# A change to a kernel

A Trainium2 kernel in raw Bass. Each change is traced through the code before it is run; then its result is given, and at the end why.

## The inputs

The reference program's inputs, by name, type and shape:

~~~text
x: float32 [2, 1024, 256]
ctx_1024: float32 [2, 77, 256]
mask_BxS2_bk0: bool [2, 77]
g_xattn: float32 [1]
g_ffn: float32 [1]
L0_xattn_W: float32 [256, 256]
L0_xattn_b: float32 [256]
L0_ffn_w_router: float32 [256, 8]
L0_ffn_fc1_w: float32 [8, 256, 512]
L0_ffn_fc2_w: float32 [8, 256, 256]
L0_ffn_gate_w: float32 [256, 512]
L0_ffn_up_w: float32 [256, 512]
L0_ffn_down_w: float32 [512, 256]
~~~

## The kernel

This version passes the check below. Parts that the changes do not touch are left out, as marked.

~~~python
import concourse.bass as bass
from concourse import mybir
from contextlib import ExitStack
# ... lines 4 to 9 stand in the diff
ACT = mybir.ActivationFunctionType
X = mybir.AxisListType.X
P = 128
B, S, D = 2, 1024, 256
J = 77
E, I = 8, 256
F = 512
TOK = B * S
NT = TOK // P
TB = S // P
NG = 8
GT = NT // NG
GN = GT * P
K = D // P
FC = F // P
NS = 4
SN = TOK // NS
ST = SN // P
UNITS = NS * FC
# ... lines 29 to 34 stand in the diff
EPS = 1e-5
SCH = 6
WCH = 3 * E
CHUNKS = SCH + WCH
SLOTS = 4
LOADS = 8
SMALL = 2 + K + K * E
NH = 2
HT = NT // NH
IN_A = 7
HELD = 2
U0 = UNITS - HELD
MID = tuple(IN_A + 2 * i for i in range(5))
LAST = tuple(range(CHUNKS - 3, CHUNKS))
# ... lines 49 to 55 stand in the diff
    parts_v = parts.rearrange("(k g p t) d -> k g p t d", k=2, g=NS, t=ST)
    with ExitStack() as ctx:
        here = [16640]
        def at_byte(name, shape, dt, byte):
            return nc.alloc_sbuf_tensor_at(name, shape, dt, offset=byte)
        def sb(name, shape, dt=F32):
# ... lines 62 to 68 stand in the diff
        def sem(name):
            return ctx.enter_context(nc.semaphore(name))
        ew_hi_at = here[0]
        ew_hi = sb("ew_hi", [P, WCH, 512], F32R)
        ew_lo_at = here[0]
        ew_lo = sb("ew_lo", [P, WCH, 512], F32R)
        sw_at = here[0]
        sw_hi = sb("sw_hi", [P, SCH, 512], F32R)
# ... lines 77 to 83 stand in the diff
        ht_lo = sb("ht_lo", [P, K, TOK], F32R)
        act = sb("act", [P, 2, 512])
        act_hi_at = here[0]
        act_hi = sb("act_hi", [P, 2, 512], F32R)
        act_lo_at = here[0]
        act_lo = sb("act_lo", [P, 2, 512], F32R)
        sw_raw = at_byte("sw_raw", [P, SCH, 512], F32, sw_at + SCH * 2048)
        ew_raw = at_byte("ew_raw", [P, WCH, 512], F32, ew_lo_at)
        a1 = ew_hi_at + 12 * 2048
        xn = [at_byte(f"xn{i}", [P, GT, D], F32, a1 + 2048 * i) for i in range(2)]
        xt_hi = [at_byte(f"xt_hi{i}", [P, K, GN], F32R, a1 + 4096 + 2048 * i) for i in range(2)]
        xt_lo = [at_byte(f"xt_lo{i}", [P, K, GN], F32R, act_lo_at + 2048 * i) for i in range(2)]
        xp = [at_byte(f"xp{i}", [P, K, GN], F32, a1 + 8192 + 2048 * i) for i in range(2)]
        wt = at_byte("wt", [P, K, D], F32, a1 + 12288)
        wt_hi = at_byte("wt_hi", [P, K, D], F32R, act_hi_at)
        wt_lo = at_byte("wt_lo", [P, K, D], F32R, act_hi_at + 2048)
        y_raw = at_byte("y_raw", [J, B, D], F32, a1 + 14336)
        y_lo = at_byte("y_lo", [J, B, D], F32R, a1 + 14336)
        y_hi = at_byte("y_hi", [J, B, D], F32R, ew_hi_at + 6 * 2048)
        yT = at_byte("yT", [P, K, B * J], F32, a1 + 16384)
        yp = at_byte("yp", [P, K, B * J], F32, a1 + 17664)
        a2 = a1 + 18944
        s_in = [at_byte(f"s_in{i}", [P, GT, J], F32, a2 + 640 * i) for i in range(2)]
        eT_hi = [at_byte(f"eT_hi{i}", [J, GN], F32R, a2 + 1280 + 1024 * i) for i in range(2)]
        eT_lo = [at_byte(f"eT_lo{i}", [J, GN], F32R, ew_hi_at + 7 * 2048 + 1024 * i) for i in range(2)]
        mbias = at_byte("mbias", [P, B, J], F32, a2 + 3328)
        mrow = at_byte("mrow", [P, B, J], U8, a2 + 3968)
        a3 = ew_hi_at + 8 * 2048
        lgx = at_byte("lgx", [P, HT, 2 * E], F32, a3)
        lg = at_byte("lg", [P, HT, E], F32, a3 + 512)
        qa = at_byte("qa", [P, HT, E], F32, a3 + 768)
        oh = at_byte("oh", [P, 2, HT, E], F32, a3 + 1024)
        place = at_byte("place", [P, HT, E], F32, a3 + 1536)
        q = at_byte("q", [P, 2, HT, E], F32, a3 + 1792)
        cmp9 = at_byte("cmp9", [P, N_TILES, E + 1], F32, a3 + 4096)
        cmp9b = at_byte("cmp9b", [P, N_TILES, E + 1], F32, a3 + 4096 + 1408)
        m_xt_hi = at_byte("m_xt_hi", [P, 2, D], F32R, ht_hi_at)
        m_xt_lo = at_byte("m_xt_lo", [P, 2, D], F32R, ht_hi_at + 2048)
# ... lines 122 to 124 left out
        ident = sb("ident", [P, P])
        ones = sb("ones", [P, P], BF16)
        before = sb("before", [P, P], BF16)
# ... lines 128 to 135 left out
        mv1 = sb("mv1", [P, NT, 2])
        nm1 = sb("nm1", [P, NT])
        ve1 = sb("ve1", [P, NT])
        rs1 = sb("rs1", [P, NT])
        st2 = sb("st2", [P, NT, 6])
        mv2 = sb("mv2", [P, NT, 2])
        nm2 = sb("nm2", [P, NT])
        ve2 = sb("ve2", [P, NT])
        rs2 = sb("rs2", [P, NT])
        nb2 = sb("nb2", [P, NT])
        s_max = sb("s_max", [P, NT])
        s_sum = sb("s_sum", [P, NT])
        s_inv = sb("s_inv", [P, NT])
        pick = sb("pick", [P, NT, E], BF16)
        mx = sb("mx", [P, 2, NT])
        idx = sb("idx", [P, 2, NT])
        wsm = sb("wsm", [P, 4, NT])
        slotf = sb("slotf", [P, 2, HT])
        slot = sb("slot", [P, NH, 2, HT], I32)
        e_m8 = sb("e_m8", [P, E])
        e_reg = sb("e_reg", [P, E])
        tix = sb("tix", [P, N_TILES])
# ... lines 158 to 165 left out
        t_exp = sb("t_exp", [P, N_TILES])
        t_expm = sb("t_expm", [P, N_TILES])
        t_w = sb("t_w", [P, N_TILES], I32)
        t_off = sb("t_off", [P, N_TILES], I32)
        t_offf = sb("t_offf", [P, N_TILES])
# ... lines 171 to 194 stand in the diff
        def after(eng, name, value):
            if not (isinstance(value, int) and value <= 0):
                eng.wait_ge(s[name], value)
        def bc_mid(ap, n):
            return ap.unsqueeze(1).broadcast_to([ap.shape[0], n, ap.shape[1]])
        def bc_last(ap, n):
            return ap.unsqueeze(2).broadcast_to([ap.shape[0], ap.shape[1], n])
        def at(t3, i):
            return t3[:, bass.ds(i, 1), :].rearrange("p a d -> p (a d)")
# ... lines 204 to 214 left out
        def cut_lo(eng, i):
            after(eng, "chunk_h", i + 1)
            raw_, hi_, lo_ = chunk_bufs(i)
            eng.tensor_tensor(out=lo_, in0=raw_, in1=hi_.bitcast(F32), op=ALU.subtract)\
# ... lines 219 to 221 left out
        def _(sp):
            def load_x(g):
                b, t = g // (NG // B), GT * (g % (NG // B))
                sp.dma_start(acc[:, GT * g:GT * g + GT, :], x_v[b, :, t:t + GT, :]).then_inc(x_in[g], 16)
            sp.dma_start(acc[0:P // 2, 0:GT, :], x_v[0, 0:P // 2, 0:GT, :]).then_inc(x_in[0], 16)
            load_x(1)
            sp.dma_start(sm[:], small).then_inc(small_in, 16)
            sp.dma_start(mrow[:], mask).then_inc(mask_in, 16)
            sp.wait_ge(x_in[0], 32)
            for g in range(2, NG):
                load_x(g)
            for i in range(0, CHUNKS, 2):
                c = ORDER[i]
# ... lines 235 to 253 stand in the diff
                     for p in range(SLOTS)]
                for p in range(SLOTS):
                    sp.wait_ge(part_out[p], n[p])
                for g in range(NS):
                    if g >= 2:
                        sp.wait_ge(landed[g - 2], 16)
                    sp.dma_start(buf[:, ST * g:ST * g + ST, :], parts_v[part, g])\
                        .then_inc(landed[g], 16)
            for g in range(NS - 1):
                after(sp, "done", g + 1)
                b, t = g // (NS // B), ST * (g % (NS // B))
                sp.dma_start(out_v[b, :, t:t + ST, :], acc[:, ST * g:ST * g + ST, :]).then_inc(s["outs"], 16)
            after(sp, "dn_added", TOK // P)
            sp.dma_start(out_v[B - 1, :, TB - 2:TB, :], acc[:, NT - 2:NT, :]).then_inc(s["outs"], 16)
            for p in range(SLOTS):
                sp.wait_ge(part_out[p], 16 * ((N_TILES + SLOTS - 1 - p) // SLOTS))
            after(sp, "outs", 16 * (NS + 1))
        @block.gpsimd
        def _(pool):
            pool.memset(ident[:], 0.0).then_inc(s["const_i"], 1)
            pool.memset(half[:], -0.5).then_inc(s["const_m"], 1)
            pool.wait_ge(s["const_i"], 1)
            pool.affine_select(out=ident[:], in_=ident[:], compare_op=ALU.not_equal, fill=1.0, base=0,
                               pattern=[[-1, P]], channel_multiplier=1).then_inc(s["const_i"], 1)
            pool.wait_ge(s["const_m"], 1)
            pre = {"1": 0, "2": 0}
            def rstd(which, sl, ve, mv, nm, rs):
                n = sl.stop - sl.start
                pool.tensor_scalar(ve[:, sl], mv[:, sl, 1], EPS, None, ALU.add).then_inc(s["pre" + which], 1)
                pool.tensor_scalar(nm[:, sl], mv[:, sl, 0], -1.0, None, ALU.mult).then_inc(s["pre" + which], 1)
# ... lines 284 to 289 left out
            def norm_first(g):
                after(pool, "rstd1", g + 1)
                after(pool, "xt_ps", g - 1)
                for j in range(GT):
                    i = GT * g + j
                    pool.tensor_scalar(xn[g % 2][:, j, :], acc[:, i, :], nm1[:, i:i + 1], rs1[:, i:i + 1],
                                       ALU.add, ALU.mult).then_inc(s["xn_ready"], 1)
            def rstd_second(g):
                pool.wait_ge(s["mean2"], g + 1)
                sl = slice(GT * g, GT * g + GT)
                rstd("2", sl, ve2, mv2, nm2, rs2).then_inc(s["pow2"], 1)
                pool.wait_ge(s["pow2"], g + 1)
                pool.tensor_tensor(out=nb2[:, sl], in0=nm2[:, sl], in1=rs2[:, sl], op=ALU.mult).then_inc(s["rstd2"], 1)
# ... lines 303 to 312 left out
            def constants():
                pool.wait_ge(s["const_c"], 1)
                pool.affine_select(out=before[:], in_=ones[:], compare_op=ALU.is_gt, fill=0.0, base=0,
                                   pattern=[[1, P]], channel_multiplier=-1).then_inc(s["const_c"], 1)
                for t_, step_, n_, base_, by_row in ((e_m8, 1, E, -E, 0), (e_reg, REGION, E, 0, 0),
                                                     (tix, 1, N_TILES, 0, 0), (e9, 1, E + 1, 0, 0),
# ... lines 319 to 325 stand in the diff
                pool.memset(pad_rows[:, D + 1:ROW], 0.0).then_inc(s["const_r"], 3)
            def weight_fields(h):
                sl = slice(HT * h, HT * h + HT)
                after(pool, "tg_half", 2)
                after(pool, "w_tanh", h + 1)
                pool.tensor_scalar(hrows[:, sl, D + 2], wsm[:, 3, sl], tgh[:, 0:1], tgh[:, 0:1], ALU.mult, ALU.add)\
                    .then_inc(s["fields"], 1)
                pool.tensor_scalar(hrows[:, sl, D + 3], wsm[:, 3, sl], tgh[:, 1:2], None, ALU.mult)\
# ... lines 334 to 349 stand in the diff
                if t + 2 < NG:
                    norm_first(t + 2)
                if 0 <= t - 2:
                    rstd_second(t - 2)
# ... lines 354 to 371 left out
            scatter(0, 12, 2 * HT)
# ... lines 373 to 378 left out
            scatter(1, 11, 2 * HT)
            for i in LAST:
                cut_lo(pool, i)
            for t in range(N_TILES):
                after(pool, "dst_f", t + 1)
                after(pool, "y_sb", t + 1)
# ... lines 385 to 389 left out
        def _(a):
            a.dma_start(acc[P // 2:P, 0:GT, :], x_v[0, P // 2:P, 0:GT, :]).then_inc(x_in[0], 16)
# ... lines 392 to 394 left out
            def hi(out_, in_, name):
                return a.activation(out_, in_, ACT.Identity).then_inc(s[name], 1)
# ... lines 397 to 405 left out
            hi(wr[:, :, 0:E], wr_raw, "wr_h")
            a.wait_ge(wt_in, 16)
            hi(wt_hi[:], wt[:], "wt_h")
            def cut_context():
                a.wait_ge(y_in, 16)
                after(a, "tanh_g", 1)
                a.activation(y_hi[:], y_raw[:], ACT.Identity, scale=tg[0:J, 0:1]).then_inc(s["y_h"], 1)
            def context_relu():
                after(a, "yp_ps", 1)
                for o in range(K):
                    a.activation(yp[:, o, :], bank[5][:, o * B * J:(o + 1) * B * J], ACT.Relu, bias=bcol[:, o:o + 1])\
                        .then_inc(s["yp_r"], 1)
            def copy_xt(g):
                after(a, "xt_ps", g + 1)
                after(a, "xp_ps", K * (g - 1))
                hi(xt_hi[g % 2][:].rearrange("p k n -> p (k n)"), bank[0][:], "xt_h")
            def project_relu(g):
                after(a, "sc_ps", g - 1)
                for o in range(K):
                    after(a, "xp_ps", K * g + o + 1)
                    a.activation(xp[g % 2][:, o, :], BP[o][:, 0:GN], ACT.Relu, bias=bcol[:, o:o + 1])\
                        .then_inc(s["xp"], 1)
            def softmax_exp(g):
                after(a, "sc_max", g + 1)
                for j in range(GT):
                    i = GT * g + j
                    a.activation(s_in[g % 2][:, j, :], s_in[g % 2][:, j, :], ACT.Exp, bias=s_max[:, i:i + 1],
                                 accum_out=s_sum[:, i:i + 1]).then_inc(s["sc_exp"], 1)
            def copy_eT(g):
                after(a, "eT_ps", g + 1)
                after(a, "mt_ps", g - 1)
                hi(eT_hi[g % 2][:], bank[3][0:J, 0:GN], "eT_h")
            def norm_second(g):
# ... lines 439 to 446 stand in the diff
            def silu(n):
                after(a, "gate_ps", n + 1)
                after(a, "act_l", n - 1)
                a.activation(act[:, n % 2, :], GU[n % 2][0][:], ACT.Silu).then_inc(s["sil"], 1)
            def silu_hi(n):
                after(a, "prod", n + 1)
                after(a, "dn_ps", n - 1)
                hi(act_hi[:, n % 2, :], act[:, n % 2, :], "act_h")
            def weight_tanh(h):
                sl = slice(HT * h, HT * h + HT)
# ... lines 457 to 462 left out
            for t in range(NG):
# ... lines 464 to 471 left out
                    copy_eT(t - 1)
                if t == 3:
                    norm_second(0)
                if 4 <= t < NG - 1:
# ... lines 476 to 481 stand in the diff
            norm_second(NG - 3)
            softmax_exp(NG - 1)
# ... lines 484 to 500 stand in the diff
                    weight_tanh(1)
                silu(n)
                more = 3 if n < 6 else 2
                for j in range(i, i + more):
                    cut_hi(j)
# ... lines 506 to 514 stand in the diff
                a.activation(act[:, p, 0:I], M_H[p][:, 0:I], ACT.Silu).then_inc(s["m_sil"], 1)
            def m_a(t, p):
                after(a, "aT_ps", t + 1)
                after(a, "y2_ps", t - 1)
                hi(act_hi[:, p, 0:I], M_A[:, 0:I], "aT_h")
            def m_y(t, p):
                after(a, "y2_ps", t + 1)
                after(a, "w_f", t + 1)
                if t >= SLOTS:
                    a.wait_ge(part_out[t % SLOTS], 16 * (t // SLOTS))
# ... lines 525 to 532 stand in the diff
            m_x(2, 0)
            m_silu(1, 1)
            after(a, "dn_ps", U0)
            m_a(0, 0)
            m_x(3, 1)
            for t in range(2, N_TILES):
                m_silu(t, t % 2)
                m_a(t - 1, 1 - t % 2)
                if t + 2 < N_TILES:
                    m_x(t + 2, t % 2)
                m_y(t - 2, t % 2)
            m_a(N_TILES - 1, (N_TILES - 1) % 2)
            for t in (N_TILES - 2, N_TILES - 1):
                m_y(t, t % 2)
            after(a, "aT_ps", N_TILES)
            silu(U0)
            silu_hi(U0)
            for n in range(U0 + 1, UNITS):
                silu(n)
                silu_hi(n)
            after(a, "dn_added", TOK // P - 2)
            a.dma_start(out_v[B - 1, :, TB - ST:TB - 2, :], acc[:, NT - ST:NT - 2, :]).then_inc(s["outs"], 16)
        @block.vector
        def _(v):
            TT, TS, STT = v.tensor_tensor, v.tensor_scalar, v.scalar_tensor_tensor
            def lo(out_, in_, hi_, name):
                return TT(out_, in_, hi_.bitcast(F32), ALU.subtract).then_inc(s[name], 1)
            def stats_first(g):
                v.wait_ge(x_in[g], 16 if g else 32)
                for j in range(GT):
                    v.bn_stats(st1[:, GT * g + j, :], acc[:, GT * g + j, :]).then_inc(s["stats1"], 1)
# ... lines 564 to 567 left out
            def softmax_in(g):
                after(v, "sc_ps", g + 1)
                after(v, "eT_ps", g - 1)
                TT(s_in[g % 2][:], bank[2][:, 0:GT * J].rearrange("p (t j) -> p t j", t=GT),
                   bc_mid(mbias[:, batch_of(g), :], GT), ALU.add).then_inc(s["sc_in"], 1)
                after(v, "sc_in", g + 1)
                v.tensor_reduce(s_max[:, GT * g:GT * g + GT], s_in[g % 2][:], X, ALU.max, negate=True)\
                    .then_inc(s["sc_max"], 1)
            def softmax_out(g):
                sl = slice(GT * g, GT * g + GT)
                after(v, "sc_exp", GT * (g + 1))
                v.reciprocal(s_inv[:, sl], s_sum[:, sl]).then_inc(s["s_inv"], 1)
            def residual(g):
                after(v, "mt_ps", g + 1)
                after(v, "s_inv", g + 1)
                for j in range(GT):
                    i = GT * g + j
                    STT(out=acc[:, i, :], in0=bank[4][:, j * D:j * D + D], scalar=s_inv[:, i:i + 1], in1=acc[:, i, :],
                        op0=ALU.mult, op1=ALU.add).then_inc(s["resid"], 1)
            def stats_second(g):
                for j in range(GT):
                    after(v, "resid", GT * g + j + 1)
                    v.bn_stats(st2[:, GT * g + j, :], acc[:, GT * g + j, :]).then_inc(s["stats2"], 1)
                after(v, "stats2", GT * g + GT)
                for j in range(GT):
                    ins = v.bn_aggr(mv2[:, GT * g + j, :], st2[:, GT * g + j, :])
                ins.then_inc(s["mean2"], 1)
            def turn_x(g):
                after(v, "xt_h", g + 1)
                lo(xt_lo[g % 2][:].rearrange("p k n -> p (k n)"), bank[0][:],
                   xt_hi[g % 2][:].rearrange("p k n -> p (k n)"), "xt_l")
# ... lines 599 to 604 stand in the diff
                lo(ht_lo[:, :, sl], bank[5][:].rearrange("p (k n) -> p k n", k=K), ht_hi[:, :, sl], "ht_l")
            def product(n):
                after(v, "sil", n + 1)
                after(v, "up_ps", n + 1)
                if n // FC < NS - 1:
                    TT(act[:, n % 2, :], act[:, n % 2, :], GU[n % 2][1][:], ALU.mult).then_inc(s["prod"], 1)
                else:
                    STT(out=act[:, n % 2, :], in0=act[:, n % 2, :], scalar=tg[:, 1:2], in1=GU[n % 2][1][:],
                        op0=ALU.mult, op1=ALU.mult).then_inc(s["prod"], 1)
            def product_lo(n):
                after(v, "act_h", n + 1)
                after(v, "dn_ps", n - 1)
                lo(act_lo[:, n % 2, :], act[:, n % 2, :], act_hi[:, n % 2, :], "act_l")
            def add_down(g):
                after(v, "dn_ps", FC * g + FC if g < NS - 1 else 0)
                for j in range(ST):
                    i = ST * g + j
                    down_ = BD[g][j // 2][:, (j % 2) * D:(j % 2) * D + D]
                    if g < NS - 1:
                        STT(out=acc[:, i, :], in0=down_, scalar=tg[:, 1:2], in1=acc[:, i, :],
                            op0=ALU.mult, op1=ALU.add).then_inc(s["dn_added"], 1)
                    else:
                        after(v, "last_ps", j // 2 + 1)
                        TT(acc[:, i, :], acc[:, i, :], down_, ALU.add).then_inc(s["dn_added"], 1)
            v.wait_ge(x_in[0], 32)
            for j in range(GT):
                v.bn_stats(st1[:, j, :], acc[:, j, :]).then_inc(s["stats1"], 1)
# ... lines 632 to 634 left out
                TS(ve1[:, j:j + 1], mv1[:, j, 1:2], EPS, None, ALU.add).then_inc(s["var_first"], 1)
# ... lines 636 to 647 left out
            TS(mbias[:], mrow[:], -BIG, None, ALU.mult).then_inc(s["mask_b"], 1)
# ... lines 649 to 651 left out
            TS(tgh[:, 0:1], tg[:, 1:2], 0.5, None, ALU.mult).then_inc(s["tg_half"], 1)
            TS(tgh[:, 1:2], tg[:, 1:2], -1.0 / TOK, None, ALU.mult).then_inc(s["tg_half"], 1)
# ... lines 654 to 674 left out
            def second_choice(h):
# ... lines 676 to 678 left out
                TT(pick[:, sl, :], oh[:, 0], oh[:, 1], ALU.add).then_inc(s["picked"], 1)
            def weigh(h):
                sl = slice(HT * h, HT * h + HT)
                after(v, "picked", h + 1)
                TT(wsm[:, 0, sl], idx[:, 0, sl], idx[:, 1, sl], ALU.is_lt).then_inc(s["wts"], 1)
                TT(wsm[:, 1, sl], mx[:, 0, sl], mx[:, 1, sl], ALU.subtract).then_inc(s["wts"], 1)
                TT(hrows[:, sl, D + 1], idx[:, 0, sl], idx[:, 1, sl], ALU.min).then_inc(s["low_expert"], 1)
# ... lines 686 to 688 left out
            def slots(h, ps):
                after(v, "rank_ps", h + 1)
                rk = ps[:, 0:HT * E].rearrange("p (t e) -> p t e", e=E)
                TT(place[:], rk, bc_mid(e_reg[:], HT), ALU.add).then_inc(s["placed"], 1)
# ... lines 693 to 705 left out
            for t in range(1, NG):
# ... lines 707 to 713 left out
                if t == 1:
                    after(v, "y_h", 1)
                    STT(out=y_lo[:], in0=y_raw[:], scalar=tg[0:J, 0:1], in1=y_hi[:].bitcast(F32), op0=ALU.mult,
                        op1=ALU.subtract).then_inc(s["y_l"], 1)
# ... lines 718 to 727 left out
                    first_choice(0)
                turn_e(t - 1)
                if 3 <= t < NG - 1:
                    turn_x(t + 1)
                if t == 3:
# ... lines 733 to 738 stand in the diff
            residual(NG - 2)
# ... lines 740 to 746 stand in the diff
            residual(NG - 1)
            stats_second(NG - 1)
            product_lo(0)
# ... lines 750 to 763 stand in the diff
            cut_later(4)
            slots(1, bank[5])
            v.tensor_copy(cnt[:], bank[5][:, HT * E:(HT + 1) * E]).then_inc(s["tb"], 1)
            product_lo(4)
            product(5)
            add_down(0)
            cut_later(5)
            product_lo(5)
# ... lines 772 to 774 left out
            then(TS(cnti[:, 1, :], cnt[:], float(P - 1), None, ALU.add), "tb")
            then(TS(cnti[:, 2, :], cnti[:, 1, :], 7, None, ALU.arith_shift_right), "tb")
            then(v.tensor_copy(cum[:, 0, :], cnti[:, 2, :]), "tb")
            product(6)
            for i, d in enumerate((1, 2, 4)):
                v.tensor_copy(cum[:, i + 1, 0:d], cum[:, i, 0:d]).then_inc(s["tb"], 1)
                n["tb"] += 1
                then(TT(cum[:, i + 1, d:E], cum[:, i, d:E], cum[:, i, 0:E - d], ALU.add), "tb")
            for k in range(2):
                TS(turns_f[:, k, :], down3[:], cum[:, 3, E - 2 + k:E - 1 + k], None, ALU.add).then_inc(s["tb"], 1)
            n["tb"] += 2
            product_lo(6)
# ... lines 787 to 789 left out
            TS(turns_n[:], turns_i[:], 2, 4, ALU.arith_shift_right, ALU.logical_shift_left).then_inc(s["tiles_known"], 1)
            then(TT(cmp9[:, :, 0:E], bc_mid(cum[:, 3, :], N_TILES), bc_last(tix[:], E), ALU.is_le), "tb")
            then(v.tensor_reduce(t_exp[:], cmp9[:, :, 0:E], X, ALU.add), "tb")
            TS(t_w[:], t_exp[:], float(E - 1), None, ALU.min).then_inc(s["tiles_known"], 1)
            TS(t_expm[:], t_exp[:], -float(E), None, ALU.add).then_inc(s["t_expm"], 1)
            then(TT(cum[:, 4, :], cum[:, 3, :], cum[:, 0, :], ALU.subtract), "tb")
            product(7)
            then(STT(out=cum[:, 2, :], in0=cum[:, 4, :], scalar=-float(P), in1=e_reg[:], op0=ALU.mult, op1=ALU.add), "tb")
            v.memset(cmp9b[:, :, E], float(PAD_ROW)).then_inc(s["tb"], 1)
            n["tb"] += 1
            then(STT(out=cmp9b[:, :, 0:E], in0=bc_last(tix[:], E), scalar=float(P), in1=bc_mid(cum[:, 2, :], N_TILES),
                     op0=ALU.mult, op1=ALU.add), "tb")
            product_lo(7)
            cut_later(7)
            then(TT(cmp9[:], bc_mid(e9[:], N_TILES), bc_last(t_exp[:], E + 1), ALU.is_equal), "tb")
            then(TT(cmp9b[:], cmp9b[:], cmp9[:], ALU.mult), "tb")
            then(v.tensor_reduce(t_offf[:], cmp9b[:], X, ALU.add), "tb")
            v.tensor_copy(t_off[:], t_offf[:]).then_inc(s["tiles_known"], 1)
            for u in range(8, U0 - 1):
                product(u)
                if u % FC == 1:
                    add_down(u // FC - 1)
# ... lines 812 to 829 stand in the diff
            def m_a(t, p):
# ... lines 831 to 838 stand in the diff
            m_x(2, 0)
            add_down(NS - 2)
            m_prod(1, 1)
            m_a(0, 0)
# ... lines 843 to 845 left out
            for t in range(2, N_TILES):
                m_prod(t, t % 2)
                m_a(t - 1, 1 - t % 2)
                if t + 2 < N_TILES:
                    m_x(t + 2, t % 2)
                    m_dst(t + 2)
            m_a(N_TILES - 1, (N_TILES - 1) % 2)
            def add_low(g):
                sl = slice(ST * g, ST * g + ST)
                v.wait_ge(low_in[g], 16)
                after(v, "dn_added", ST * min(g + 1, NS - 1))
                TT(acc[:, sl, :], acc[:, sl, :], low_buf[:, sl, :], ALU.add).then_inc(s["low_added"], 1)
            def add_high(g):
                sl = slice(ST * g, ST * g + ST)
                v.wait_ge(high_in[g], 16)
                after(v, "low_added", g + 1)
                TT(acc[:, sl, :], acc[:, sl, :], high_buf[:, sl, :], ALU.add).then_inc(s["done"], 1)
# ... lines 863 to 865 left out
            product(U0)
            add_low(3)
            product_lo(U0)
            product(U0 + 1)
            add_high(0)
            product_lo(U0 + 1)
# ... lines 872 to 877 left out
        def _(pe):
# ... lines 879 to 897 left out
            def turn_x(g):
# ... lines 899 to 906 left out
                ins.then_inc(s["xt_ps"], 1)
            def project(g):
# ... lines 909 to 911 left out
                for i, (w_, x_) in enumerate(((wt_hi, xt_hi), (wt_lo, xt_hi), (wt_hi, xt_lo))):
                    if i == 2:
                        after(pe, "xt_l", g + 1)
                    for o in range(K):
# ... lines 916 to 918 left out
                        if i == 2:
                            ins.then_inc(s["xp_ps"], 1)
            def scores(g):
                after(pe, "xp", K * (g + 1))
                after(pe, "yp_r", K)
                after(pe, "sc_in", g)
                b = batch_of(g)
                for j in range(GT):
                    for k in range(K):
                        ins = pe.matmul(bank[2][:, j * J:(j + 1) * J], xp[g % 2][:, k, j * P:j * P + P],
                                        yp[:, k, b * J:(b + 1) * J], start=k == 0, stop=k == K - 1)
                ins.then_inc(s["sc_ps"], 1)
            def turn_e(g):
                after(pe, "sc_exp", GT * (g + 1))
                after(pe, "eT_l", g)
                for j in range(GT):
                    ins = pe.transpose(bank[3][0:J, j * P:(j + 1) * P], s_in[g % 2][:, j, :], ident[:])
                ins.then_inc(s["eT_ps"], 1)
            def matched(g):
                after(pe, "y_l", 1)
                after(pe, "eT_l", g + 1)
                after(pe, "resid", GT * g)
                b = batch_of(g)
                for j in range(GT):
                    ins = mm3(bank[4][:, j * D:j * D + D],
                              lambda k: both(eT_hi[g % 2], eT_lo[g % 2], full_, slice(j * P, j * P + P)),
                              lambda k: both(y_hi, y_lo, full_, b, full_), 1)
                ins.then_inc(s["mt_ps"], 1)
            def turn_h(g):
                after(pe, "h_ready", GT * (g + 1))
                after(pe, "yp_r", K)
                after(pe, "ht_l", g)
# ... lines 951 to 957 stand in the diff
                for j in range(GT):
                    i = GT * g + j
                    at_ = i * 2 * E
                    for k in range(K):
                        pe.matmul(bank[6][:, at_:at_ + 2 * E], ht_hi[:, k, i * P:(i + 1) * P], wr[:, k, :],
                                  start=k == 0, stop=False, skip_group_check=True)
                        ins = pe.matmul(bank[6][:, at_:at_ + E], ht_lo[:, k, i * P:(i + 1) * P], wr[:, k, 0:E],
                                        start=False, stop=k == K - 1, skip_group_check=True)
                ins.then_inc(s["lg_ps"], 1)
            def rank_in_tile(h, ps):
                here_ = HT * h
                pe.matmul(ps[:, 0:HT * E], before[:], pick[:, here_:here_ + HT, :].rearrange("p t e -> p (t e)"),
                          start=True, stop=False, skip_group_check=True)
            def rank_past(h, ps, j):
                t0, t1 = max(0, j + 1 - HT * h), HT + 1 if h == NH - 1 else HT
                return pe.matmul(ps[:, t0 * E:t1 * E].rearrange("p (t e) -> p t e", e=E), ones[:],
                                 bc_mid(pick[:, j, :], t1 - t0), start=False, stop=t1 == t0 + 1, skip_group_check=True)
            def rank_first(ps):
                after(pe, "picked", 1)
                rank_in_tile(0, ps)
                for j in range(HT - 1):
                    ins = rank_past(0, ps, j)
                ins.then_inc(s["rank_ps"], 1)
            def shared_in(ps, n, c, name):
                g, f = n // FC, n % FC
                mm3(ps[:], lambda k: both(sw_hi, sw_lo, full_, c + k, slice(f * P, f * P + P)),
                    lambda k: both(ht_hi, ht_lo, full_, k, slice(g * SN, (g + 1) * SN)), K).then_inc(s[name], 1)
            def gate(n):
                after(pe, "ht_l", (SN // GN) * (n // FC + 1))
# ... lines 987 to 1048 left out
            def add_high():
                pe.wait_ge(high_in[NS - 1], 16)
# ... lines 1051 to 1088 left out
            rank_first(bank[7])
# ... lines 1090 to 1092 left out
            after(pe, "eT_l", NG)
# ... lines 1094 to 1099 left out
            after(pe, "resid", NT)
            after(pe, "placed", 1)
            down(0)
            router(NG - 2)
            turn_h(NG - 1)
            down(1)
            router(NG - 1)
# ... lines 1107 to 1125 stand in the diff
                    lambda k: weights(e, k, 0, 512), K).then_inc(s["h1_ps"], 1)
            def m_turn_a(t, p):
                after(pe, "m_prod", t + 1)
                after(pe, "aT_l", t)
                for k in range(K):
                    ins = pe.transpose(M_A[:, k * P:(k + 1) * P], act[:, p, k * P:(k + 1) * P], ident[:])
                ins.then_inc(s["aT_ps"], 1)
            def m_down(t, p, e):
                after(pe, "aT_l", t + 1)
                after(pe, "y_sb", t - 1)
                mm3(M_Y[p][:, 0:D], lambda k: both(act_hi, act_lo, full_, p, slice(k * P, k * P + P)),
                    lambda k: weights(e, 2, k * D, k * D + D), K).then_inc(s["y2_ps"], 1)
            after(pe, "slots", NH)
# ... lines 1139 to 1168 stand in the diff
                    e.append(expert_of(t + 1))
                    m_up(t + 1, 1 - p, e[t + 1])
            m_turn_a(N_TILES - 1, (N_TILES - 1) % 2)
            for t in (N_TILES - 2, N_TILES - 1):
                m_down(t, t % 2, e[t])
            after(pe, "aT_l", N_TILES)
            gate_up(U0)
            after(pe, "m_prod", N_TILES)
            gate_up(U0 + 1)
            down(U0)
            down(U0 + 1)
# ... lines 1180 to 1212 left out
~~~

## The check

Each version is built for the chip and then run in the instruction-level simulator with its race detector on. The run must end, and the outputs must be finite and agree with the reference within bounds. A version can fail by a data race, a semaphore race, a deadlock, NaN or inf, wrong values, a read of memory that it has not written, or a refusal by the build. The simulator fills memory that was never written with NaN and refuses most reads of bytes that still belong to an earlier tile.

## Change 1, to the kernel above

~~~diff
--- before.py
+++ after.py
@@ -4,6 +4,7 @@
 F32 = mybir.dt.float32
 F32R = mybir.dt.float32r
 BF16 = mybir.dt.bfloat16
+F16 = mybir.dt.float16
 I32 = mybir.dt.int32
 U8 = mybir.dt.uint8
 ALU = mybir.AluOpType
@@ -29,6 +30,7 @@
 REGION = TOK + P
 PAD_ROW = E * REGION
 ROW = D + 4
+UP = 2048.0
 N_TILES = (2 * TOK + E * (P - 1)) // P
 NOWHERE = 1.0e6
 BIG = 1.0e30
@@ -49,7 +51,7 @@
 LATER = {3: 1, 4: 1, 5: 1, 6: 1, 7: 1, 8: 1, 9: 2, 10: 2, 11: 2, 12: 3}
 ORDER = list(range(SCH + 8)) + list(range(SCH + 12, CHUNKS)) + list(range(SCH + 8, SCH + 12))
 def build(nc, x, ctx_t, ctx_in, mask, small, W_t, chunks, out):
-    rows = nc.dram_tensor("rows", [PAD_ROW + P, ROW], F32).ap()
+    rows = nc.dram_tensor("rows", [PAD_ROW + P, 2 * ROW], F16).ap()
     parts = nc.dram_tensor("parts", [2 * TOK, D], F32).ap()
     x_v = x.rearrange("b (p t) d -> b p t d", t=TB)
     out_v = out.rearrange("b (p t) d -> b p t d", t=TB)
@@ -62,7 +64,7 @@
             n = 1
             for d in shape[1:]:
                 n *= d
-            n *= 2 if dt is BF16 else 1 if dt is U8 else 4
+            n *= 2 if dt in (BF16, F16) else 1 if dt is U8 else 4
             h = at_byte(name, shape, dt, here[0])
             here[0] += (n + 31) // 32 * 32
             return h
@@ -77,7 +79,10 @@
         sw_lo = sb("sw_lo", [P, SCH, 512], F32R)
         acc = sb("acc", [P, NT, D])
         hrows_at = here[0]
-        hrows = sb("hrows", [P, NT, ROW])
+        hrows = sb("hrows", [P, NT + GT, ROW])
+        hparts = at_byte("hparts", [P, NT + GT, 2 * ROW], F16, hrows_at)
+        xt16 = at_byte("xt16", [P, LOADS, 2 * K, P], F16, hrows_at)
+        xinfo = at_byte("xinfo", [P, LOADS, 4], F32, hrows_at + LOADS * 1024)
         ht_hi_at = here[0]
         ht_hi = sb("ht_hi", [P, K, TOK], F32R)
         ht_lo_at = here[0]
@@ -171,24 +176,27 @@
         dst_tmp = sb("dst_tmp", [P, N_TILES])
         dst = sb("dst", [P, N_TILES], I32)
         w_t = sb("w_t", [P, N_TILES])
+        pad_at = here[0]
         pad_rows = sb("pad_rows", [P, ROW])
+        pad_parts = at_byte("pad_parts", [P, 2 * ROW], F16, pad_at)
         assert here[0] <= 229376, here[0]
         bank = [ctx.enter_context(nc.psum_tensor(f"bank{i}", [P, 512], F32)) for i in range(8)]
         GU = ((bank[0], bank[1]), (bank[2], bank[3]))
         BD = ((bank[4], bank[7]), (bank[5], bank[6]), (bank[4], bank[7]), (bank[5], bank[6]))
         BP = (bank[1], bank[7])
-        M_H, M_Y, M_A, M_X = (bank[2], bank[3]), (bank[4], bank[7]), bank[1], bank[0]
+        M_H, M_Y, M_A = (bank[2], bank[3]), (bank[4], bank[7]), bank[1]
         names = """const_i const_c const_r const_m stats1 mean1 mean_first var_first rstd_first pre1 rstd1 xn_first xn_ready yp_ps yp_r tanh_g tg_half mask_b wr_h wr_l
-            xt_ps xt_h xt_l wt_h wt_l y_h y_l xp_ps xp sc_ps sc_in sc_max sc_exp eT_ps eT_h eT_l mt_ps s_inv resid stats2 mean2 pre2 pow2 rstd2 h_ready
+            xt_ps xt_h xt_l wt_h wt_l y_h y_l xp_ps xp sc_ps sc_in sc_max sc_exp eT_ps eT_h eT_l mt_ps s_inv resid stats2 mean2 pre2 pow2 rstd2 h_ready h_hi h_lo
             hT_ps ht_h ht_l lg_ps lg_read rt picked rank_ps placed wts low_expert w_sign w_tanh fields slots t_expm scattered pads tb tiles_known
             chunk_h chunk_lp chunk_lv gate_ps up_ps sil prod act_h act_l dn_ps dn_added
-            xT_ps xT_h xT_l h1_ps m_sil m_prod aT_ps aT_h aT_l y2_ps y_sb dst_t dst_f w_f
+            xT_h xT_l h1_ps m_sil m_prod aT_ps aT_h aT_l y2_ps y_sb dst_t dst_f w_f
             low_added done last_ps outs""".split()
         s = {n: sem(n) for n in names}
         x_in = [sem(f"x_in{g}") for g in range(NG)]
         small_in, wt_in, yT_in, y_in, mask_in = (sem(n) for n in ("small_in", "wt_in", "yT_in", "y_in", "mask_in"))
         chunk_in = [sem(f"chunk_in{i}") for i in range(CHUNKS // 2)]
         tile_in = [sem(f"tile_in{i}") for i in range(LOADS)]
+        info_in = [sem(f"info_in{i}") for i in range(LOADS)]
         part_out = [sem(f"part_out{i}") for i in range(SLOTS)]
         low_in = [sem(f"low_in{g}") for g in range(NS)]
         high_in = [sem(f"high_in{g}") for g in range(NS)]
@@ -235,19 +243,23 @@
                 to = sw_raw[:, c:c + 2, :] if c < SCH else ew_raw[:, c - SCH:c - SCH + 2, :]
                 sp.dma_start(to, chunks[c:c + 2].rearrange("c p n -> p c n")).then_inc(chunk_in[i // 2], 16)
             after(sp, "const_r", 6)
-            sp.dma_start(rows[PAD_ROW:PAD_ROW + P, :], pad_rows[:]).then_inc(s["pads"], 16)
+            sp.dma_start(rows[PAD_ROW:PAD_ROW + P, :], pad_parts[:]).then_inc(s["pads"], 16)
             after(sp, "tb", 2)
             for e in range(E):
                 c = sp.value_load(cnti[0:1, 0, e:e + 1], min_val=0, max_val=TOK)
-                sp.dma_start(rows[bass.ds(c + e * REGION, P), :], pad_rows[:]).then_inc(s["pads"], 16)
+                sp.dma_start(rows[bass.ds(c + e * REGION, P), :], pad_parts[:]).then_inc(s["pads"], 16)
             after(sp, "pads", 16 * (E + 1))
             after(sp, "scattered", 16 * 2 * NT)
             after(sp, "tiles_known", 3)
             for t in range(N_TILES):
-                after(sp, "xT_ps", t - LOADS + 1)
+                after(sp, "xT_h", t - LOADS + 1)
+                after(sp, "xT_l", t - LOADS + 1)
                 after(sp, "w_f", t - LOADS + 1)
                 off = sp.value_load(t_off[0:1, t:t + 1], min_val=0, max_val=PAD_ROW)
-                sp.dma_start(hrows[:, t % LOADS, :], rows[bass.ds(off, P), :]).then_inc(tile_in[t % LOADS], 16)
+                sp.dma_start_transpose(xt16[:, t % LOADS], rows[bass.ds(off, P), 0:2 * D])\
+                    .then_inc(tile_in[t % LOADS], 16)
+                sp.dma_start(xinfo[:, t % LOADS, :].bitcast(F16), rows[bass.ds(off, P), 2 * D:2 * ROW])\
+                    .then_inc(info_in[t % LOADS], 16)
             for part, landed, buf in ((0, low_in, low_buf), (1, high_in, high_buf)):
                 least = (TOK if part == 0 else 2 * TOK) // P // SLOTS
                 n = [sp.value_load(turns_n[0:1, part, p:p + 1], min_val=16 * least, max_val=16 * N_TILES)
@@ -319,7 +331,7 @@
                                                      (down3, -1, SLOTS, SLOTS - 1, 0)):
                     pool.iota(t_[:], pattern=[[step_, n_]], base=base_, channel_multiplier=by_row,
                               allow_small_or_imprecise_dtypes=True).then_inc(s["const_c"], 1)
-                pool.iota(hrows[:, :, D].rearrange("p (g t) -> p g t", g=NS), pattern=[[SN, NS], [1, ST]], base=0,
+                pool.iota(hrows[:, 0:NT, D].rearrange("p (g t) -> p g t", g=NS), pattern=[[SN, NS], [1, ST]], base=0,
                           channel_multiplier=ST, allow_small_or_imprecise_dtypes=True).then_inc(s["const_r"], 1)
                 pool.memset(pad_rows[:, 0:D], 0.0).then_inc(s["const_r"], 1)
                 pool.memset(pad_rows[:, D:D + 1], NOWHERE).then_inc(s["const_r"], 1)
@@ -334,16 +346,16 @@
                     .then_inc(s["fields"], 1)
             def scatter(h, n0, n1):
                 if n0 == 0:
-                    after(pool, "h_ready", HT * (h + 1))
                     after(pool, "fields", 2 * (h + 1))
                     after(pool, "low_expert", h + 1)
                     after(pool, "const_r", 6)
                     after(pool, "slots", h + 1)
                 for n in range(n0, n1):
                     k, i = n % 2, n // 2
+                    after(pool, "h_lo", (HT * h + i) // GT + 1)
                     pool.indirect_dma_start(
                         out=rows, out_offset=bass.IndirectOffsetOnAxis(ap=slot[:, h, k, i:i + 1], axis=0),
-                        in_=hrows[:, HT * h + i, :], in_offset=None, bounds_check=PAD_ROW - 1, oob_is_err=False,
+                        in_=hparts[:, HT * h + i, :], in_offset=None, bounds_check=PAD_ROW - 1, oob_is_err=False,
                     ).then_inc(s["scattered"], 16)
             done = 0
             for t in range(NG):
@@ -439,8 +451,15 @@
                 after(a, "rstd2", g + 1)
                 for j in range(GT):
                     i = GT * g + j
-                    a.activation(hrows[:, i, 0:D], acc[:, i, :], ACT.Identity, bias=nb2[:, i:i + 1],
+                    a.activation(hrows[:, i + GT, 0:D], acc[:, i, :], ACT.Identity, bias=nb2[:, i:i + 1],
                                  scale=rs2[:, i:i + 1]).then_inc(s["h_ready"], 1)
+            def high_part(g):
+                after(a, "h_ready", GT * (g + 1))
+                after(a, "hT_ps", g)
+                after(a, "h_lo", g)
+                i = GT * g
+                a.activation(hparts[:, i:i + GT, 0:D], hrows[:, i + GT:i + 2 * GT, 0:D], ACT.Identity, scale=UP)\
+                    .then_inc(s["h_hi"], 1)
             def turn_h(g):
                 after(a, "hT_ps", g + 1)
                 hi(ht_hi[:, :, g * GN:(g + 1) * GN], bank[5][:].rearrange("p (k n) -> p k n", k=K), "ht_h")
@@ -476,6 +495,8 @@
                     copy_xt(t + 1)
                 if 4 <= t:
                     norm_second(t - 3)
+                if 5 <= t:
+                    high_part(t - 5)
                 for i in range(done, done + chunks_at(t)):
                     cut_hi(i)
                 done += chunks_at(t)
@@ -484,17 +505,22 @@
             turn_h(NG - 4)
             copy_eT(NG - 1)
             weight_tanh(0)
+            high_part(3)
             silu(0)
             turn_h(NG - 3)
+            high_part(4)
             norm_second(NG - 2)
             silu(1)
             silu_hi(0)
             turn_h(NG - 2)
             silu_hi(1)
+            high_part(5)
             norm_second(NG - 1)
             silu(2)
             turn_h(NG - 1)
             silu_hi(2)
+            high_part(6)
+            high_part(7)
             i = IN_A
             for n in range(3, U0 - 1):
                 if n == 5:
@@ -506,9 +532,10 @@
                 i += more
                 silu_hi(n)
             def m_x(t, p):
-                after(a, "xT_ps", t + 1)
+                a.wait_ge(tile_in[t % LOADS], 16 * (t // LOADS + 1))
                 after(a, "h1_ps", t - 1)
-                hi(m_xt_hi[:, p, :], M_X[:, 0:D], "xT_h")
+                a.activation(m_xt_hi[:, p, :].rearrange("p (k n) -> p k n", k=K), xt16[:, t % LOADS, 0:K, :],
+                             ACT.Identity, scale=1.0 / UP).then_inc(s["xT_h"], 1)
             def m_silu(t, p):
                 after(a, "h1_ps", t + 1)
                 after(a, "aT_ps", t - 1)
@@ -525,8 +552,8 @@
                 a.activation(y_out[:, t % SLOTS, :], M_Y[p][:, 0:D], ACT.Identity, scale=w_t[:, t:t + 1])\
                     .then_inc(s["y_sb"], 1)
             silu(U0 - 1)
+            silu_hi(U0 - 1)
             m_x(0, 0)
-            silu_hi(U0 - 1)
             m_x(1, 1)
             after(a, "act_l", U0)
             m_silu(0, 0)
@@ -599,6 +626,11 @@
             def turn_e(g):
                 after(v, "eT_h", g + 1)
                 lo(eT_lo[g % 2][:], bank[3][0:J, 0:GN], eT_hi[g % 2][:], "eT_l")
+            def low_part(g):
+                after(v, "h_hi", g + 1)
+                i = GT * g
+                STT(out=hparts[:, i:i + GT, D:2 * D], in0=hrows[:, i + GT:i + 2 * GT, 0:D], scalar=UP,
+                    in1=hparts[:, i:i + GT, 0:D], op0=ALU.mult, op1=ALU.subtract).then_inc(s["h_lo"], 1)
             def turn_h(g):
                 after(v, "ht_h", g + 1)
                 sl = slice(g * GN, (g + 1) * GN)
@@ -733,6 +765,8 @@
                     stats_first(6)
                 if t == 4:
                     stats_first(7)
+                if 6 <= t:
+                    low_part(t - 6)
             softmax_in(NG - 1)
             second_choice(0)
             weigh(0)
@@ -740,7 +774,9 @@
             turn_h(NG - 4)
             turn_e(NG - 1)
             slots(0, bank[7])
+            low_part(2)
             turn_h(NG - 3)
+            low_part(3)
             stats_second(NG - 2)
             softmax_out(NG - 1)
             product(0)
@@ -750,14 +786,18 @@
             product(1)
             turn_h(NG - 2)
             product_lo(1)
+            low_part(4)
             product(2)
             turn_h(NG - 1)
             product_lo(2)
+            low_part(5)
             read_logits(1)
             first_choice(1)
             product(3)
             second_choice(1)
             product_lo(3)
+            low_part(6)
+            low_part(7)
             cut_later(3)
             weigh(1)
             product(4)
@@ -812,18 +852,20 @@
                 cut_later(u)
                 product_lo(u)
             def m_x(t, p):
-                after(v, "xT_h", t + 1)
-                lo(m_xt_lo[:, p, :], M_X[:, 0:D], m_xt_hi[:, p, :], "xT_l")
+                v.wait_ge(tile_in[t % LOADS], 16 * (t // LOADS + 1))
+                after(v, "h1_ps", t - 1)
+                TS(m_xt_lo[:, p, :].rearrange("p (k n) -> p k n", k=K), xt16[:, t % LOADS, K:2 * K, :], 1.0 / UP,
+                   None, ALU.mult).then_inc(s["xT_l"], 1)
             def m_dst(t):
                 i = t % LOADS
-                v.wait_ge(tile_in[i], 16 * (t // LOADS + 1))
+                v.wait_ge(info_in[i], 16 * (t // LOADS + 1))
                 after(v, "t_expm", 1)
-                TS(dst_tmp[:, t:t + 1], hrows[:, i, D + 1:D + 2], t_expm[:, t:t + 1], float(TOK),
+                TS(dst_tmp[:, t:t + 1], xinfo[:, i, 1:2], t_expm[:, t:t + 1], float(TOK),
                    ALU.not_equal, ALU.mult).then_inc(s["dst_t"], 1)
                 after(v, "dst_t", t + 1)
-                TT(dst[:, t:t + 1], dst_tmp[:, t:t + 1], hrows[:, i, D:D + 1], ALU.add).then_inc(s["dst_f"], 1)
-                STT(out=w_t[:, t:t + 1], in0=dst_tmp[:, t:t + 1], scalar=hrows[:, i, D + 3:D + 4],
-                    in1=hrows[:, i, D + 2:D + 3], op0=ALU.mult, op1=ALU.add).then_inc(s["w_f"], 1)
+                TT(dst[:, t:t + 1], dst_tmp[:, t:t + 1], xinfo[:, i, 0:1], ALU.add).then_inc(s["dst_f"], 1)
+                STT(out=w_t[:, t:t + 1], in0=dst_tmp[:, t:t + 1], scalar=xinfo[:, i, 3:4],
+                    in1=xinfo[:, i, 2:3], op0=ALU.mult, op1=ALU.add).then_inc(s["w_f"], 1)
             def m_prod(t, p):
                 after(v, "m_sil", t + 1)
                 TT(act[:, p, 0:I], act[:, p, 0:I], M_H[p][:, I:2 * I], ALU.mult).then_inc(s["m_prod"], 1)
@@ -831,8 +873,8 @@
                 after(v, "aT_h", t + 1)
                 lo(act_lo[:, p, 0:I], M_A[:, 0:I], act_hi[:, p, 0:I], "aT_l")
             product(U0 - 1)
+            product_lo(U0 - 1)
             m_x(0, 0)
-            product_lo(U0 - 1)
             m_x(1, 1)
             m_dst(0)
             m_prod(0, 0)
@@ -951,7 +993,7 @@
                 for k in range(K):
                     for j in range(GT):
                         ins = pe.transpose(bank[5][:, k * GN + j * P:k * GN + j * P + P],
-                                           hrows[:, GT * g + j, k * P:(k + 1) * P], ident[:])
+                                           hrows[:, GT * g + GT + j, k * P:(k + 1) * P], ident[:])
                 ins.then_inc(s["hT_ps"], 1)
             def router(g):
                 after(pe, "ht_l", g + 1)
@@ -1107,19 +1149,13 @@
             gate_up(3)
             for n in range(4, U0 - 1):
                 gate_up_down(n, n - 2)
-            def m_turn_x(t, p):
-                i = t % LOADS
-                pe.wait_ge(tile_in[i], 16 * (t // LOADS + 1))
-                after(pe, "xT_l", t)
-                for k in range(K):
-                    ins = pe.transpose(M_X[:, k * P:(k + 1) * P], hrows[:, i, k * P:(k + 1) * P], ident[:])
-                ins.then_inc(s["xT_ps"], 1)
             def expert_of(t):
                 return nc.values_load(t_w[0:1, bass.ds(t, 1)], engines=(mybir.EngineType.PE,), min_val=0,
                                       max_val=E - 1, skip_runtime_bounds_check_because="t_w is held to 0..E-1")
             def weights(e, c, lo_, hi_):
                 return tuple(at(w, 3 * e + c)[:, lo_:hi_] for w in (ew_hi, ew_lo))
             def m_up(t, p, e):
+                after(pe, "xT_h", t + 1)
                 after(pe, "xT_l", t + 1)
                 after(pe, "m_prod", t - 1)
                 mm3(M_H[p][:], lambda k: both(m_xt_hi, m_xt_lo, full_, p, slice(k * P, k * P + P)),
@@ -1139,30 +1175,23 @@
             after(pe, "tb", 1)
             gate_up(U0 - 1)
             down(U0 - 3)
-            after(pe, "sil", U0 - 1)
-            m_turn_x(0, 0)
             down(U0 - 2)
-            m_turn_x(1, 1)
             after(pe, "chunk_lp", IN_A + len(MID + LAST))
             after(pe, "chunk_lv", CHUNKS - IN_A - len(MID + LAST))
             after(pe, "sil", U0)
             after(pe, "tiles_known", 3)
             e = [expert_of(0)]
             m_up(0, 0, e[0])
-            m_turn_x(2, 0)
             down(U0 - 1)
             after(pe, "prod", U0)
             e.append(expert_of(1))
             m_up(1, 1, e[1])
-            m_turn_x(3, 1)
             m_turn_a(0, 0)
             e.append(expert_of(2))
             m_up(2, 0, e[2])
             after(pe, "dn_added", ST * 3)
             for t in range(2, N_TILES):
                 p = t % 2
-                if t + 2 < N_TILES:
-                    m_turn_x(t + 2, p)
                 m_turn_a(t - 1, 1 - p)
                 m_down(t - 2, p, e[t - 2])
                 if t + 1 < N_TILES:
~~~

### Trace

**Step 1. The diff in order.**
- Adds `F16`, `UP`; `rows` becomes `[PAD_ROW + P, 520]` F16; `sb` sizes F16 as 2 bytes.
- `hrows` grows to NT+GT = 18 rows; `hparts` views the same bytes as F16; `xt16` and `xinfo` lie over its first slots; `pad_parts` views `pad_rows`.
- `M_X` (bank 0) and `xT_ps` go; `h_hi`, `h_lo`, `info_in` arrive.
- SP: pads from `pad_parts`; tile loads become `dma_start_transpose` plus an info DMA, gated by `xT_h`, `xT_l`, `w_f`.
- Pool: iota over 0:NT; scatter waits `h_lo` and sends `hparts`.
- ScalarE: `norm_second` writes row i+GT; `high_part(g)` is added at several places; `m_x` reads `xt16`; `silu_hi(U0 - 1)` moves before `m_x(0)`.
- VectorE: `low_part(g)` is added at several places; `m_x` and `m_dst` read the new buffers; `product_lo(U0 - 1)` moves up.
- TensorE: `turn_h` reads row +GT; `m_turn_x` and its waits go; `m_up` gains `xT_h`.

**Step 2. Bytes of a row.** ROW = 260 words is 1040 bytes, and 520 F16 is 1040 bytes, so row i of `hparts` is row i of `hrows`. The high half is bytes 0..511, the low half 512..1023, and the four fp32 fields 1024..1039 are columns 2D:2·ROW. `pad_rows` is written in full under three memset slices, so `pad_parts` is defined. `xt16` takes 8·1024 = 8192 bytes and `xinfo` 128, ending at 8320, which is what 8 old slots took.

**Step 3. Space.** The printed allocations, from 16640: weights 122880, `acc` 16384, `hrows` 18720, `ht` 32768, `act` trio 12288, constants 1024, then the printed small ones about 5184. That is about 225888 of 229376, leaving near 3488. Lines 122-124, 128-135 and 158-165 are left out, so the total cannot be formed; the unseen names used elsewhere with visible shapes (`cum`, `cnti`, `st1`, `wr`) are a few hundred bytes. No failure is shown here.

**Step 4. Does `high_part` overwrite live data?** Group g goes to rows 2g, 2g+1, which hold normalised group g-1. Its readers are the transposes of `turn_h(g-1)`, `high_part(g-1)` and `low_part(g-1)`. The waits `after(a, "hT_ps", g)` and `after(a, "h_lo", g)` cover exactly those. `low_part(g)` writes bytes 512..1023 of the same rows after `h_hi` g+1, which carries both waits with it. No race.

**Step 5. Tile loads.** Transposes are issued from SP only in the printed code; the Trainium skill asks that two transposing streams not be in flight together, and asks for a 2-byte dtype and 32-byte alignment. F16 and 1024-byte slots at a 32-byte-aligned base meet these. The loads come after `scattered` 16·32, so every `hparts` row under `xt16` and `xinfo` was already sent. Slot reuse for t = 8 waits `xT_h` ≥ 1, `xT_l` ≥ 1 and `w_f` ≥ 1, the readers of `xt16` and `xinfo`. Both halves are safe.

**Step 6. Expert pipeline.** `m_x(t)` on both engines waits `h1_ps` ≥ t-1, so `m_up(t-2)` has finished with `m_xt[:, p]`; `m_up` waits both `xT_h` and `xT_l` at t+1. First trip: `m_x(0)`, `m_x(1)`, `m_up(0)`, then `m_x(2)` on `h1_ps` 1. Middle trip t = 20: `m_up(21)` needs `m_x(21)`, issued in ScalarE's trip 19 on `h1_ps` 20. Last: t = 38 issues no `m_x`. The dropped `sil` U0-1 wait guarded bank 0, which only the removed transpose wrote there; `sil` U0 and `prod` U0 stay for banks 2, 3 and 1. That closes too.

**Step 7. Can the new ScalarE and VectorE waits be met in program order?** `high_part(g)` needs `h_lo` ≥ g, thus `low_part(0..g-1)`. `low_part(g)` needs `h_hi` ≥ g+1. Both queues are strict FIFO, so a blocked wait holds everything behind it.

VectorE calls: `low_part(0)` at t = 6, `(1)` at t = 7 by `if 6 <= t`, then 2 after `slots(0, bank[7])`, 3 after `turn_h(NG - 3)`, 4 after `product_lo(1)`, 5 after `product_lo(2)`, and 6 and 7 after `product_lo(3)`.

- `high_part(3)` needs `h_lo` 3, from `low_part(2)`. What VectorE waits on ScalarE for just before it, `ht_h` 5 and `eT_h` 8, ScalarE gives earlier. Met, so far as printed lines go.
- `high_part(4)` needs `h_lo` 4. VectorE's `turn_h(NG - 3)` needs `ht_h` 6, given just before it on ScalarE. Met.
- `high_part(5)` needs `h_lo` 5, after `product_lo(1)`, which needs `act_h` 2 from `silu_hi(1)`, the line before. Met.
- `high_part(6)` needs `h_lo` 6, after `product_lo(2)`, which needs `act_h` 3 from `silu_hi(2)`, the line before. Met.

**Step 8. `high_part(7)`.** ScalarE's order is `silu_hi(2)`, `high_part(6)`, `high_part(7)`, `i = IN_A`, then `for n in range(3, U0 - 1)`, whose first `silu(n)` is `silu(3)`. `high_part(7)` holds on `after(a, "h_lo", g)` with g = 7.

At that point VectorE has issued `low_part(5)`, so `h_lo` reaches 6. The seventh increment is `low_part(6)`. Before it stand `read_logits(1)`, `first_choice(1)`, `product(3)`, `second_choice(1)`, `product_lo(3)`.

`product(3)` begins with `after(v, "sil", n + 1)`, that is `sil` ≥ 4. `sil` is raised only in `silu`, whose earlier calls are 0, 1 and 2, giving 3. The fourth is `silu(3)`, behind `high_part(7)`.

So ScalarE waits for `h_lo` 7, held behind `product(3)`; VectorE waits for `sil` 4, held behind `high_part(7)`. Could another line break it? `h_lo` is a new name with its one increment in `low_part`, and all eight calls are printed. The ScalarE hunk from `turn_h(NG - 4)` to `if n == 5:` and the VectorE hunk around `product(3)` are both contiguous. Nothing else raises either semaphore. The two engines stop for ever.

**Step 9. The rest.** Pool then stalls too, at the latest in `scatter(1, ...)`, which needs `h_lo` 8 for its last rows, and SP never passes `scattered`, so the transposes are never issued. Even the first tile load lies beyond the stall.

**Step 10. Forecast.** The cycle depends on program order and fixed counts alone, so it holds on every schedule and comes before the whole expert phase. The unseen allocation lines leave a small chance of a refusal for space. The expected failure is a deadlock: `high_part(7)` against `product(3)`.

Verdict before the run: it deadlocks (chance of passing: 3 in 100).

### Result

The version read memory that it had not written, or went out of bounds.

~~~text
RuntimeError: Attempt to read data for sbuf tensor pad_parts_150 (id: 107) accessed memory that's potentially conflicting with
  - pad_rows_149 (line 62, 
~~~

## Trying a fix

The message, cut after `line 62,`, names a read through `pad_parts` of bytes that `pad_rows` still owns. The pad DMAs read `pad_parts`, while only memsets of `pad_rows` write those bytes, so step 2's "defined" is not enough. `hparts` has the same slip: `scatter` sends all 520 columns, yet the last 8 were written through `hrows` by the iota, `weigh` and `weight_fields`. Change 1 added both aliases. The repair must view the written tensor itself, so `bitcast(F16)` of `pad_rows` and `hrows` serves; `xt16` and `xinfo` are written by their own DMAs. The run stopped before step 8's cycle, which is real: `high_part(7)` needs `h_lo` 7, while `low_part(6)` stands behind `product(3)`, which needs `silu(3)`. `low_part(6)` goes directly after `low_part(5)`.

~~~diff
--- before.py
+++ after.py
@@ -81,5 +81,5 @@
         hrows_at = here[0]
         hrows = sb("hrows", [P, NT + GT, ROW])
-        hparts = at_byte("hparts", [P, NT + GT, 2 * ROW], F16, hrows_at)
+        hparts = hrows[:].bitcast(F16)
         xt16 = at_byte("xt16", [P, LOADS, 2 * K, P], F16, hrows_at)
         xinfo = at_byte("xinfo", [P, LOADS, 4], F32, hrows_at + LOADS * 1024)
@@ -177,7 +177,5 @@
         dst = sb("dst", [P, N_TILES], I32)
         w_t = sb("w_t", [P, N_TILES])
-        pad_at = here[0]
         pad_rows = sb("pad_rows", [P, ROW])
-        pad_parts = at_byte("pad_parts", [P, 2 * ROW], F16, pad_at)
         assert here[0] <= 229376, here[0]
         bank = [ctx.enter_context(nc.psum_tensor(f"bank{i}", [P, 512], F32)) for i in range(8)]
@@ -244,9 +242,9 @@
                 sp.dma_start(to, chunks[c:c + 2].rearrange("c p n -> p c n")).then_inc(chunk_in[i // 2], 16)
             after(sp, "const_r", 6)
-            sp.dma_start(rows[PAD_ROW:PAD_ROW + P, :], pad_parts[:]).then_inc(s["pads"], 16)
+            sp.dma_start(rows[PAD_ROW:PAD_ROW + P, :], pad_rows[:].bitcast(F16)).then_inc(s["pads"], 16)
             after(sp, "tb", 2)
             for e in range(E):
                 c = sp.value_load(cnti[0:1, 0, e:e + 1], min_val=0, max_val=TOK)
-                sp.dma_start(rows[bass.ds(c + e * REGION, P), :], pad_parts[:]).then_inc(s["pads"], 16)
+                sp.dma_start(rows[bass.ds(c + e * REGION, P), :], pad_rows[:].bitcast(F16)).then_inc(s["pads"], 16)
             after(sp, "pads", 16 * (E + 1))
             after(sp, "scattered", 16 * 2 * NT)
@@ -792,4 +790,5 @@
             product_lo(2)
             low_part(5)
+            low_part(6)
             read_logits(1)
             first_choice(1)
@@ -797,5 +796,4 @@
             second_choice(1)
             product_lo(3)
-            low_part(6)
             low_part(7)
             cut_later(3)
~~~

Each byte is now read through the tensor that wrote it, and no space is added. `low_part(6)` needs `h_hi` 7, which `high_part(6)` gives once `low_part(5)` brings `h_lo` to 6; then `high_part(7)` gets `h_lo` 7 and `silu(3)` follows. The risks are the `bitcast` on a three-dimensional view, left-out waits around the loops, and the transposing loads, which the first run never reached. Chance of passing: 70 in 100.

The patched version produced NaN or inf.

~~~text
NonfiniteError: hrows_54 has 10 nan elements, 0.015024038461538462%
~~~

### A second try, on top of the first

The first fault is gone: the ownership refusal no longer appears. A fault that it hid now shows, and the run ended before it could settle the deadlock repair. The percentage gives 10 / 0.00015024 = 66560 elements, which is 128 × 520: one F16 row per partition, as `scatter` reads from `hparts`. The fp16 halves are finite, but the last 8 columns are four fp32 fields. A 16-bit half of a weight field reads as an fp16 NaN when its top exponent bits are all ones, about one in 32; `D + 2` and `D + 3` give 256 low halves, so about 8 are expected. Change 1 made `rows` F16. The row can travel as fp32: a finite fp16 never fills an fp32 exponent with ones. Only the transposing load needs an F16 view, and it stops before the fields. The pads and the `xinfo` load carry fields too, so they go back to F32.

~~~diff
--- before.py
+++ after.py
@@ -52,5 +52,6 @@
 ORDER = list(range(SCH + 8)) + list(range(SCH + 12, CHUNKS)) + list(range(SCH + 8, SCH + 12))
 def build(nc, x, ctx_t, ctx_in, mask, small, W_t, chunks, out):
-    rows = nc.dram_tensor("rows", [PAD_ROW + P, 2 * ROW], F16).ap()
+    rows = nc.dram_tensor("rows", [PAD_ROW + P, ROW], F32).ap()
+    rows16 = rows.bitcast(F16)
     parts = nc.dram_tensor("parts", [2 * TOK, D], F32).ap()
     x_v = x.rearrange("b (p t) d -> b p t d", t=TB)
@@ -242,9 +243,9 @@
                 sp.dma_start(to, chunks[c:c + 2].rearrange("c p n -> p c n")).then_inc(chunk_in[i // 2], 16)
             after(sp, "const_r", 6)
-            sp.dma_start(rows[PAD_ROW:PAD_ROW + P, :], pad_rows[:].bitcast(F16)).then_inc(s["pads"], 16)
+            sp.dma_start(rows[PAD_ROW:PAD_ROW + P, :], pad_rows[:]).then_inc(s["pads"], 16)
             after(sp, "tb", 2)
             for e in range(E):
                 c = sp.value_load(cnti[0:1, 0, e:e + 1], min_val=0, max_val=TOK)
-                sp.dma_start(rows[bass.ds(c + e * REGION, P), :], pad_rows[:].bitcast(F16)).then_inc(s["pads"], 16)
+                sp.dma_start(rows[bass.ds(c + e * REGION, P), :], pad_rows[:]).then_inc(s["pads"], 16)
             after(sp, "pads", 16 * (E + 1))
             after(sp, "scattered", 16 * 2 * NT)
@@ -255,7 +256,7 @@
                 after(sp, "w_f", t - LOADS + 1)
                 off = sp.value_load(t_off[0:1, t:t + 1], min_val=0, max_val=PAD_ROW)
-                sp.dma_start_transpose(xt16[:, t % LOADS], rows[bass.ds(off, P), 0:2 * D])\
+                sp.dma_start_transpose(xt16[:, t % LOADS], rows16[bass.ds(off, P), 0:2 * D])\
                     .then_inc(tile_in[t % LOADS], 16)
-                sp.dma_start(xinfo[:, t % LOADS, :].bitcast(F16), rows[bass.ds(off, P), 2 * D:2 * ROW])\
+                sp.dma_start(xinfo[:, t % LOADS, :], rows[bass.ds(off, P), D:ROW])\
                     .then_inc(info_in[t % LOADS], 16)
             for part, landed, buf in ((0, low_in, low_buf), (1, high_in, high_buf)):
@@ -354,5 +355,5 @@
                     pool.indirect_dma_start(
                         out=rows, out_offset=bass.IndirectOffsetOnAxis(ap=slot[:, h, k, i:i + 1], axis=0),
-                        in_=hparts[:, HT * h + i, :], in_offset=None, bounds_check=PAD_ROW - 1, oob_is_err=False,
+                        in_=hrows[:, HT * h + i, :], in_offset=None, bounds_check=PAD_ROW - 1, oob_is_err=False,
                     ).then_inc(s["scattered"], 16)
             done = 0
~~~

Every field now moves as fp32. The halves stay finite in both views, since a normalised row of 256 values stays below 16 and 16 × 2048 is under the fp16 limit. Bytes per row, counts and waits are unchanged. What remains unproved is the transposing load from the F16 view at a loaded row offset, its block order, the left-out waits and the accuracy of the scaled halves. Chance of passing: 70 in 100.

The patched version passed the check.

The pass confirms the whole patch for the check, not on a chip; the early `low_part(6)` was never tested alone. For the two reported faults it only quiets the check, since the same bytes move as before. It keeps the fp16 halves, giving up only F16 as the type of `rows`. Try 2's "ended before it could settle the deadlock repair" is unproven: the message does not say which `scatter` row held the NaNs.

## Why change 1 failed

The deciding rule comes from the check: for most reads, bytes must be read under the tensor that wrote them, and a second tensor laid over them is not defined by writes under the first name. Before the change both pad DMAs and `scatter` read `pad_rows` and `hrows` under their own names, and `rows` was F32.

The second fault has a rule of its own, borne out by the runs: the check for finite values goes by the dtype of the access, also where a DMA only moves bytes. A row that mixes fp16 halves with fp32 fields passes it as fp32 and may fail as F16.

Neither read would harm a chip: the code shows the same bytes, fully written and ordered by `const_r`, `h_lo`, `low_expert` and `fields`. For both, the patch only quiets the check and leaves the data unchanged. The cycle of step 8 is different: its waits could not be met on a chip either (not run).

On a chip. Only the checker objects to this; by the code and the pages no harm to the result on a chip follows (not run).

The trace in hindsight. Step 2 went wrong: "`pad_rows` is written in full under three memset slices, so `pad_parts` is defined." It assumed that a write under one name defines another name's bytes. It also let `hparts` pass: it matched the bytes of a row, but asked neither who wrote columns 2D:2·ROW nor how fp32 fields read as F16. Step 3 miscounts: the printed small allocations come to 4800 bytes, not 5184, so the printed total is 225504 and 3872 are left; its finding of no failure stands.

Step 8's cycle is sound by the code, though no run showed it as a deadlock. The patched version lacks it, because `low_part(6)` now stands before `product(3)`.

Step 10 placed that cycle before the expert phase, but never against the pad DMA, whose only printed SP waits are `x_in[0]` 32 and `const_r` 6. The first run stopped with the refusal on `pad_parts`, so the forecast of a deadlock missed.

To carry over. When a change lays a second named tensor over another's bytes to change dtype, check that every byte read under the new name was written under it, down to leftover columns. When bytes are read in another dtype, through a second tensor or a `bitcast`, check that every value is finite in it. Then rank faults by when the first such read executes.
